# A change to a kernel

A Trainium2 kernel in Tile. Each change is traced through the code before it is run; then its result is given, and at the end why.

## The inputs

The reference program's inputs, by name, type and shape:

~~~text
x: float32 [2, 64, 1024]
ctx_4096: float32 [2, 1024, 1024]
L0_xattn_x1_scale: float32 [1]
L0_xattn_x1_zp: float32 [1]
L0_xattn_x2_scale: float32 [1]
L0_xattn_x2_zp: float32 [1]
L0_attn_in_proj_w: float32 [18560, 1024]
L0_attn_conv_w: float32 [10240, 1, 4]
L0_attn_conv_b: float32 [10240]
L0_attn_dt_bias: float32 [128]
L0_attn_A_log: float32 [128]
L0_attn_D: float32 [128]
L0_attn_norm_w: float32 [8192]
L0_attn_out_proj_w: float32 [1024, 8192]
L0_ffn_base_W: float32 [1024, 1024]
L0_ffn_router_W: float32 [8, 1024]
L0_ffn_lora_A: float32 [8, 1024, 16]
L0_ffn_lora_B: float32 [8, 16, 1024]
L1_xattn_W_lin1: float32 [128, 512]
L1_xattn_b_lin1: float32 [128]
L1_xattn_W_lin2: float32 [128, 512]
L1_xattn_b_lin2: float32 [128]
L1_xattn_W_conv1: float32 [64, 128]
L1_xattn_W_conv2: float32 [128, 128]
L1_xattn_W_conv3: float32 [64, 256]
L1_attn_weight: float32 [1024, 1024]
L1_attn_mask: int32 [1024, 1024]
L1_ffn_w12: float32 [2048, 1024]
L1_ffn_b12: float32 [2048]
L1_ffn_w3: float32 [1024, 1024]
L1_ffn_b3: float32 [1024]
~~~

## The kernel

This version passes the check below. Parts that the changes do not touch are left out, as marked.

~~~python
from contextlib import ExitStack
from itertools import chain
import numpy as np
import concourse.bass as bass
import concourse.tile as tile
from concourse import mybir
from concourse._compat import with_exitstack
F32 = mybir.dt.float32
F16 = mybir.dt.float16
BF16 = mybir.dt.bfloat16
I32 = mybir.dt.int32
AF = mybir.ActivationFunctionType
ALU = mybir.AluOpType
AX = mybir.AxisListType
PSUM = bass.MemoryType.PSUM
DRAM = bass.MemoryType.DRAM
P = 128
D = 1024
KC = D // P
NB = 2
S = 64
EPS = 1e-5
ROUND = 12582912.0
DIN = 8192
G = 8
NCHUNK = 145
CPG = 8
HPG = 16
NP = 1024
K = 10
NM = 4
TP = 3
QP = 4 * TP
SG = 48
NBK = SG // TP
LPAD = 8
NPP = 1032
CP = 36
CU = 3
NCU = -(-NPP // (CP * CU))
ENGINES = {mybir.EngineType.PE, mybir.EngineType.DVE, mybir.EngineType.Activation, mybir.EngineType.Pool}
WITH_SP = ENGINES | {mybir.EngineType.SP}
PERM1 = (2, 0, 3, 1)
PERM2 = (1, 3, 0, 2)
NEG = -1.0e30
C_ID, C_U, C_C, C_B32, C_MASK, C_IDX, C_REV = 0, 128, 256, 384, 512, 544, 552
C_W = 560
# ... lines 48 to 61 left out
def spread():
    c = np.zeros((3, CP, CP // QP, P), np.float32)
    for q in range(CP // QP):
        for r in range(P):
            if r % 32 < TP * K:
                c[:, QP * q + TP * (r // 32) + (r % 32) // K, q, r] = 1.0
    return c.reshape(3 * CP, CP // QP, P)
def shifted(t, extra, dims):
    return bass.AP(t.tensor, t.offset + extra, [list(t.ap[0])] + [list(d) for d in dims])
class Kernel:
    def __init__(self, ctx, tc, a, out):
        self.ctx, self.tc, self.nc, self.a, self.out = ctx, tc, tc.nc, a, out
        self.n = 0
    def nm(self, s):
        self.n += 1
        return f"{s}_{self.n}"
    def t(self, pool, shape, dt=F32, tag=None, bufs=None):
        kw = {} if bufs is None else {"bufs": bufs}
        return pool.tile(shape, dt, tag=tag, name=self.nm(tag), **kw)
    def consts(self):
        nc = self.nc
        self.cpool = self.ctx.enter_context(self.tc.tile_pool(name="consts", bufs=1))
# ... lines 84 to 102 left out
    def stats(self, pool, src):
        nc = self.nc
        p = src.shape[0]
        n = (src.shape[1] + 511) // 512
        st = self.t(pool, [P, n, 6], tag="ln_st")
        for j in range(n):
            nc.vector.bn_stats(st[:p, j, :], src[:, 512 * j:512 * (j + 1)])
        return self.rstd(pool, st[:p], p)
    def rstd(self, pool, st, p=P):
        nc = self.nc
        mv = self.t(pool, [P, 2], tag="ln_mv")
        nc.vector.bn_aggr(mv[:p], st)
        sd = self.t(pool, [P, 1], tag="ln_sd")
        nc.scalar.activation(sd[:p], mv[:p, 1:2], AF.Sqrt, bias=self.eps[:p], scale=1.0)
        r = self.t(pool, [P, 1], tag="ln_r")
        nc.vector.reciprocal(r[:p], sd[:p])
        return mv[:, 0:1], r
# ... lines 120 to 123 left out
        def guess():
            nc.vector.bn_aggr(mv, st)
            ts(t, mv[:, 1:2], EPS, None, ALU.add)
            nc.vector.tensor_scalar(ti, t.bitcast(I32), 1, None, ALU.logical_shift_right)
            ts(yi, ti, -1.0, float(0x5F3759DF), ALU.mult, ALU.add)
            nc.vector.tensor_copy(y, yi.bitcast(F32))
        def newton():
            u = self.t(pool, [P, 1], tag="nw_u")[:p]
            for _ in range(3):
                nc.vector.scalar_tensor_tensor(u, y, t, y, ALU.mult, ALU.mult)
                ts(u, u, -0.5, 1.5, ALU.mult, ALU.add)
                nc.vector.tensor_tensor(y, y, u, ALU.mult)
# ... lines 136 to 150 left out
    def filled(self, pt, n):
        for _ in range(n):
            self.nc.tensor.matmul(pt[:, 0:256], self.ident, self.cst[:, 0:256], start=True, stop=True)
    def transposed(self, pool, ps, h, tag="hT"):
        nc = self.nc
        hT = self.t(pool, [P, KC, P], tag=tag)
        for q in range(2):
            pt = self.t(ps, [P, 4, P], tag="misc")
            for j in range(4):
                nc.tensor.transpose(pt[:, j, :], h[:, (4 * q + j) * P:(4 * q + j + 1) * P], self.ident)
            if q == 0:
                nc.vector.tensor_copy(hT[:, 0:4, :], pt)
            else:
                nc.scalar.copy(hT[:, 4:8, :], pt)
        return hT
    def quant_attention(self, sb, wp, op, gp, rp, ps, pout, ppy):
# ... lines 167 to 170 left out
        def fetch(j):
            c = self.t(op, [P, 4, D], tag="ow") if j < 2 else self.t(wp, [P, 4, D], tag="w")
            for k in range(2):
                r = 512 * (j % 2) + 256 * k
                nc.sync.dma_start(c[:, 2 * k:2 * k + 2, :], a["ctx_4096"][j // 2, r:r + 256, :].rearrange("(k p) n -> p k n", p=P))
            halves.append(c)
        for j in range(4):
            fetch(j)
# ... lines 179 to 190 left out
        def scaled(v, which):
            nc.scalar.activation(v, v, AF.Identity, bias=sc[:, 2 * which + 1:2 * which + 2], scale=inv[:, 2 * which:2 * which + 1])
        def rounded(dst, v):
            nc.vector.tensor_scalar(v, v, ROUND, ROUND, ALU.add, ALU.max)
            nc.vector.tensor_scalar(dst, v, ROUND + 255.0, ROUND + 128.0, ALU.min, ALU.subtract)
# ... lines 196 to 201 left out
        def product(dst, b, kp, cq):
            r = slice(S * b, S * (b + 1))
            for k2 in range(2):
                kc = 2 * kp + k2
                for n in range(2):
                    nc.tensor.matmul(dst[r, n, :], ones16 if dst is pc else hT[:, kc, r], cq[:, k2, 512 * n:512 * (n + 1)],
                                     start=(kc == 0), stop=(kc == KC - 1))
# ... lines 209 to 211 left out
        for i in range(2 * 4):
# ... lines 213 to 224 left out
            product(pc, b, kp, cq)
            waiting.append((po, b, kp, cq))
            if i >= 1:
                while waiting:
# ... lines 229 to 243 left out
        def update(q, c):
            nc.vector.scalar_tensor_tensor(self.x[:, c], po[:, q, :], s12, self.x[:, c], ALU.mult, ALU.add)
# ... lines 246 to 261 left out
    def mamba(self):
        nc, tc, a = self.nc, self.tc, self.a
        with ExitStack() as es:
            pool = lambda n, b, **k: es.enter_context(tc.tile_pool(name=n, bufs=b, **k))
# ... lines 266 to 286 left out
            def side(n):
                for _ in range(n):
                    next(pieces, None)
            def settle():
                while late:
                    late.pop(0)()
            def project(first, n):
                w = self.t(wp, [P, 4, KC, P], tag="w")
                nc.sync.dma_start(w[:, :n], a["in_proj_w"][:, first:first + n])
                pt = self.t(pin, [P, 4, P], tag="pin")
                for c in range(n):
                    for kc in range(KC):
                        nc.tensor.matmul(pt[:, c, :], w[:, c, kc, :], hT[:, kc, :], start=(kc == 0), stop=(kc == KC - 1))
                return pt
            def conv(dst, pt, cc):
# ... lines 302 to 307 left out
                for c in range(4):
                    rv = raw[:, c, :].rearrange("p (b s) -> p b s", b=NB)
                    pv = pre[:, c, :].rearrange("p (b s) -> p b s", b=NB)
                    for s in range(1, 4):
                        nc.vector.scalar_tensor_tensor(pv[:, :, s:], rv[:, :, :S - s], convw[:, cc + c, 3 - s:4 - s], pv[:, :, s:], ALU.mult, ALU.add)
                late.append(lambda: nc.scalar.activation(dst, pre, AF.Silu))
            dtp = self.dtp
            pt = project(0, 1)
# ... lines 316 to 367 left out
            def turned(g, st):
                _, h0 = grp(g)
                xs = st["xs"] = self.t(gp, [P, CPG, P], tag="xs", bufs=1)
                for q in range(2):
                    pt = self.t(ps, [P, 4, P], tag="misc")
                    for j in range(4):
                        nc.tensor.transpose(pt[:, j, :], st["xc"][:, 4 * q + j, :], self.ident)
                    nc.vector.tensor_tensor(xs[:, 4 * q:4 * q + 4, :].rearrange("p c (t d) -> p (c t) d", t=2),
                                            pt.rearrange("p c (t d) -> p (c t) d", t=2),
                                            dtT[:, 0, h0 + 8 * q:h0 + 8 * q + 8].unsqueeze(2).to_broadcast([P, 8, 64]), ALU.mult)
            def mixed(g, st):
                py = st["py"] = self.t(ppy, [P, NB, CPG, S], tag="py")
                for c in range(CPG):
                    for b in range(NB):
                        r = slice(S * b, S * b + S)
                        for o in range(2):
                            nc.tensor.matmul(py[64 * o:64 * o + 64, b, c, :], st["xs"][r, c, 64 * o:64 * o + 64], st["mt"][r, 2 * c + o, :],
                                             start=True, stop=True, skip_group_check=True)
# ... lines 386 to 401 left out
            def rms(g, st):
                pv = self.t(ps, [P, 1], tag="misc")
                nc.tensor.matmul(pv, st["s2"], self.ones[:, 0:1], start=True, stop=True)
                sd = self.t(gp, [P, 1], tag="sd")
                nc.scalar.activation(sd, pv, AF.Sqrt, bias=self.eps, scale=1.0 / (CPG * P))
                st["rs"] = self.t(gp, [P, 1], tag="rs")
                nc.vector.reciprocal(st["rs"], sd)
            def out_half(g, st, q):
                if q == 0 and g == G - 1:
                    st["pq"] = [self.t(ppy, [P, 2, 512], tag="py")[:, 0, :], self.t(pout, [P, 2, 512], tag="po")[:, 0, :]]
                elif q == 0:
                    po = self.t(pout, [P, 2, 512], tag="po")
                    st["po"], st["pq"] = po, [po[:, n, :] for n in range(2)]
                ow = self.t(op, [P, 4, D], tag="ow")
                nc.sync.dma_start(ow, a["out_proj_w"][:, CPG * g + 4 * q:CPG * g + 4 * q + 4, :])
                pairs = [(c, n) for n in range(2) for c in range(4)] if g == G - 1 else [(c, n) for c in range(4) for n in range(2)]
                for c, n in pairs:
                    nc.tensor.matmul(st["pq"][n], st["xc"][:, 4 * q + c, :], ow[:, c, 512 * n:512 * n + 512],
                                     start=(q == 0 and c == 0), stop=(q == 1 and c == 3))
            def accumulate(g, st):
                pf = st["po"].rearrange("p a b -> p (a b)")
                if g == 0:
                    nc.vector.tensor_scalar(acc, pf, st["rs"], None, ALU.mult)
                else:
                    nc.vector.scalar_tensor_tensor(acc, pf, st["rs"], acc, ALU.mult, ALU.add)
            prev = None
            for g in range(G):
                cs, h0 = grp(g)
                st = dict(xc=self.t(gp, [P, CPG, P], tag="xc"), sg=self.t(gp, [P, CPG, P], tag="sg"), rl=[])
                for q in range(2):
                    rl = self.t(hp, [P, 8, S], tag="rl")
                    nc.gpsimd.tensor_tensor(rl, cm.unsqueeze(1).to_broadcast([P, 8, S]),
                                            dtT[:, 1, h0 + 8 * q:h0 + 8 * q + 8].unsqueeze(2).to_broadcast([P, 8, S]), ALU.mult)
                    st["rl"].append(rl)
                for q in range(2):
                    pt = project(17 + 16 * g + 4 * q, 4)
# ... lines 438 to 478 left out
            def update(q, c):
                nc.vector.scalar_tensor_tensor(self.x[:, c], prev["pq"][q], prev["rs"], self.x[:, c], ALU.mult, ALU.add)
# ... lines 481 to 490 left out
        def base(n, kcs):
            for kc in kcs:
                nc.tensor.matmul(po[n], hT[:, kc, :], self.w_base[n][:, kc, :], start=(kc == 0), stop=False)
        def lora(n):
            nc.tensor.matmul(po[n], midT, self.w_lb[:, 512 * n:512 * n + 512], start=False, stop=True)
# ... lines 496 to 504 left out
        def first_max(v, tag):
            m, oh, k = small(1, tag + "m"), small(8, tag + "o"), small(1, tag + "k")
            nc.vector.tensor_reduce(m, v, AX.X, ALU.max)
            nc.vector.scalar_tensor_tensor(oh, v, m, rev, ALU.is_equal, ALU.mult)
            nc.vector.tensor_reduce(k, oh, AX.X, ALU.max)
            nc.vector.tensor_scalar(oh, oh, k, None, ALU.is_equal)
            return m, oh
# ... lines 512 to 542 left out
    def point_ranks(self, sb, rp, ps, other):
        nc, a = self.nc, self.a
        self.place = self.t(self.cpool, [P, NB, NM, KC], I32, tag="place")
        V = nc.vector
# ... lines 547 to 556 left out
        def split(v, tag):
            h, l = col(tag + "h"), col(tag + "l")
            V.tensor_scalar(h, v, 4097.0, None, ALU.mult)
            V.tensor_tensor(l, h, v, ALU.subtract)
            V.tensor_tensor(h, h, l, ALU.subtract)
            V.tensor_tensor(l, v, h, ALU.subtract)
            return h, l
# ... lines 564 to 574 left out
        V.tensor_scalar(c6, c6, lo, s0, ALU.subtract, ALU.mult)
        fl, up = self.t(rp, [6, NP], tag="hi_r"), self.t(rp, [6, NP], tag="lo_r")
        V.tensor_scalar(fl, c6, ROUND, ROUND, ALU.add, ALU.subtract)
        V.tensor_tensor(up, fl, c6, ALU.is_gt)
        V.tensor_tensor(fl, fl, up, ALU.subtract)
        V.tensor_scalar(fl, fl, 0.0, 1023.0, ALU.max, ALU.min)
        yield
        yield
        pq = self.t(ps, [P, KC, 6], tag="misc")
        for c in range(KC):
            nc.tensor.transpose(pq[:, c, :], fl[:, c * P:(c + 1) * P], self.ident[:6, :6])
        X = self.t(sb, [P, 3, 2, 2, NB, KC], I32, tag="X")
        for v in range(2):
            for j in range(3):
                src = pq.rearrange("p c (b j) -> p b c j", b=NB)[:, :, :, (1 - j if v and j < 2 else j)]
                V.tensor_copy(X[:, j, 0, v], src)
        X = X.rearrange("p j k v b c -> p j k (v b c)")
        W = 2 * NB * KC
        ts = lambda o, i, s1, op, s2=None, op2=None: V.tensor_scalar(o, i, s1, s2, op, op2) if op2 else V.tensor_scalar(o, i, s1, None, op)
        tt = V.tensor_tensor
        AND, OR, XOR, SHL, SHR, SAR = (ALU.bitwise_and, ALU.bitwise_or, ALU.bitwise_xor, ALU.logical_shift_left,
                                       ALU.logical_shift_right, ALU.arith_shift_right)
        V.tensor_copy(X[:, :, 1, :], X[:, :, 0, :])
        H = [X[:, j, 1, :] for j in range(3)]
        iw = lambda tag: self.t(sb, [P, W], I32, tag=tag)
        m, d, u, w = iw("hm"), iw("hd"), iw("hu"), iw("hw")
        for k in range(9, 0, -1):
            low = (1 << k) - 1
            yield
            for i in range(3):
                ts(m, H[i], 31 - k, SHL, 31, SAR)
                if i == 0:
                    ts(u, m, low, AND)
                    tt(H[0], H[0], u, XOR)
                else:
                    tt(d, H[0], H[i], XOR)
                    tt(u, d, m, OR)
                    tt(w, u, m, XOR)
                    ts(u, u, low, AND)
                    ts(w, w, low, AND)
                    tt(H[0], H[0], u, XOR)
                    tt(H[i], H[i], w, XOR)
        yield
        tt(H[1], H[1], H[0], XOR)
        tt(H[2], H[2], H[1], XOR)
        ts(d, H[2], 1, SHR)
        for s in (1, 2, 4, 8):
            ts(u, d, s, SHR)
            tt(d, d, u, XOR)
        for i in range(3):
            tt(H[i], H[i], d, XOR)
        yield
        Y = self.t(sb, [P, 3, 2 * W], I32, tag="Y")
        XX = X.rearrange("p j k w -> p j (k w)")
        for s, mask in ((16, 0x030000FF), (8, 0x0300F00F), (4, 0x030C30C3), (2, 0x09249249)):
            ts(Y, XX, s, SHL)
            tt(Y, Y, XX, OR)
            ts(XX, Y, mask, AND)
        key = self.t(sb, [P, 2 * W], I32, tag="key")
        ts(key, XX[:, 0, :], 2, SHL)
        ts(Y[:, 0, :], XX[:, 1, :], 1, SHL)
        tt(key, key, Y[:, 0, :], OR)
        tt(key, key, XX[:, 2, :], OR)
        yield
        hl_i = self.t(sb, [P, 2, 2 * W], I32, tag="hl_i")
        ts(hl_i[:, 0, :], key, 10, SHR)
        ts(hl_i[:, 1, :], key, 1023, AND, 10, SHL)
        idx = self.t(sb, [P, KC], I32, tag="idx")
        V.tensor_copy(idx, self.cst[:, C_IDX:C_IDX + KC])
        lo3 = hl_i[:, 1, :].rearrange("p (w c) -> p w c", c=KC)
        tt(lo3, lo3, idx.unsqueeze(1).to_broadcast([P, 2 * W // KC, KC]), OR)
        hl = self.t(sb, [P, 2, 2 * W], tag="hl")
        V.tensor_copy(hl, hl_i)
        V.tensor_scalar(hl[:, 0, :], hl[:, 0, :], 1048576.0, None, ALU.mult)
        yield
        yield
        pk = self.t(ps, [P, P], tag="misc")
        nc.tensor.transpose(pk, hl.rearrange("p a w -> p (a w)"), self.ident)
        hlT = self.t(sb, [P, P], tag="hlT")
        V.tensor_copy(hlT, pk)
        rows = self.t(self.dram, [2, NM, NB, NP], tag="rows")
        yield
        nc.scalar.dma_start(rows.rearrange("a m b (c p) -> (a m b c) p", p=P), hlT)
        neg = self.t(sb, [P, 2 * W], tag="neg")
        V.tensor_scalar(neg, hl[:, 1, :], -1.0, None, ALU.mult)
        tables, loaded = [], []
        def fetch(mm, b):
            hi_r, lo_r = self.t(rp, [P, NP], tag="hi_r"), self.t(rp, [P, NP], tag="lo_r")
            nc.scalar.dma_start(hi_r, rows[0, mm, b, :].partition_broadcast(P))
            nc.scalar.dma_start(lo_r, rows[1, mm, b, :].partition_broadcast(P))
            loaded.append((hi_r, lo_r))
        def scatter(k, c):
            g, rank, place = tables[k]
            nc.gpsimd.indirect_dma_start(out=place[:, :], out_offset=bass.IndirectOffsetOnAxis(ap=rank[:, c:c + 1], axis=0),
                                         in_=self.cst[:, C_IDX + c:C_IDX + c + 1], in_offset=None)
        order = [(mm, b) for mm in range(NM) for b in range(NB)]
        yield
        fetch(*order[0])
        yield
        for j, (mm, b) in enumerate(order):
            hi_r, lo_r = loaded.pop(0)
            sums = self.t(sb, [P, KC], tag="sums", bufs=2)
            for c in range(KC):
                yield
                if c == 2 and j + 1 < len(order):
                    fetch(*order[j + 1])
                cc = (mm * NB + b) * KC + c
                df = self.t(rp, [P, NP], tag="df")
                V.scalar_tensor_tensor(df, hi_r, hl[:, 0, cc:cc + 1], lo_r, ALU.subtract, ALU.add)
                nc.scalar.activation(df, df, AF.Sign, bias=neg[:, cc:cc + 1], scale=1.0, accum_out=sums[:, c:c + 1])
                if j >= 4:
                    scatter(c % 4, 2 * (j - 4) + c // 4)
            rank = self.t(sb, [P, KC], I32, tag="rank", bufs=8)
            V.tensor_scalar(rank, sums, -0.5, 0.5 * (NP - 1), ALU.mult, ALU.add)
            tables.append((b * NM + mm, rank, self.t(self.dram, [NP, 1], tag=f"place{b}{mm}")))
        for k in range(4 * KC):
            if k % 3 == 0:
                yield
                next(other, None)
            scatter(4 + k % 4, k // 4)
        yield
        for _ in other:
            yield
        pl = self.t(sb, [NB * NM * KC, P], tag="hlT")
        def fetch_places(pl=pl, tables=tables):
            for g, rank, place in tables:
                nc.sync.dma_start(pl[KC * g:KC * g + KC, :], place.rearrange("(g p) a -> g (p a)", p=P))
        def turn_places(ps, pl=pl):
            pt = self.t(ps, [P, NB * NM * KC], tag="misc")
            nc.tensor.transpose(pt, pl, self.ident[0:64, 0:64])
            V.tensor_copy(self.place.rearrange("p b m c -> p (b m c)"), pt)
        self.fetch_places, self.turn_places = fetch_places, turn_places
    def fused_weights(self, layer, rp, gp, pin):
        nc, a = self.nc, self.a
        o = 64 * layer
        buf = self.t(rp, [P, NP], tag="lo_r")
        wl, wc, wv = buf[:, 0:2 * P].rearrange("p (h n) -> p h n", h=2), buf[:, 2 * P:2 * P + 260].rearrange("p (m c) -> p m c", m=NM), buf[:, 520:520 + o]
        nc.vector.memset(wc[:, :, 64:65], 0.0)
        nc.sync.dma_start(wl, a[f"W_lin{layer}_n"])
        nc.sync.dma_start(wc[:, :, 0:64], a[f"W_lin{layer}_c"])
        nc.sync.dma_start(wc[:, 0, 64:65], a[f"b_lin{layer}"].unsqueeze(1))
        nc.sync.dma_start(wv, a[f"W_conv{layer}"])
        return self.fused_pieces(layer, wl, wc, wv, gp, pin)
    def fused_pieces(self, layer, wl, wc, wv, gp, pin):
        nc, o = self.nc, 64 * layer
        wz, wctr = self.gw[layer]
        pt = self.t(pin, [P, 512], tag="pin")
        pz = pt[:, 0:2 * o].rearrange("p (h n) -> p h n", h=2)
        for hp in range(2):
            nc.tensor.matmul(pz[:, hp, :], wl[:, hp, :], wv, start=True, stop=True)
        for m in range(NM):
            nc.tensor.matmul(pt[:65, 2 * o:3 * o], wc[:, m, :], wv, start=(m == 0), stop=(m == NM - 1))
        yield
        rest = self.t(gp, [P, 2, o], tag="cpre")
        nc.vector.tensor_copy(rest, pz)
        for j in range(3):
            nc.vector.tensor_copy(wz[j], rest)
            if j < 2:
                nc.vector.tensor_tensor(rest, rest, wz[j], ALU.subtract)
        nc.vector.tensor_copy(wctr, pt[:65, 2 * o:3 * o])
        yield
    def neighbours(self, ph, perm, start):
        nc, ps, layer, b = self.nc, self.g_ps, ph["layer"], ph["b"]
        o = 64 * layer
        plan = []
        def begin():
            f = ph["f"] = ph["f"] if layer == 1 else ph["first"]["out"]
            if start:
                fT = self.t(self.g_feat, [P, KC, 64], tag="fT", bufs=1)
                pt = self.t(ps, [P, KC, 64], tag="misc")
                for c in range(KC):
                    nc.tensor.transpose(pt[:, c, :], f[:, c * P:(c + 1) * P], self.ident[0:64, 0:64])
                ph["fT"] = fT, pt
        def begin1():
            f = ph["f"]
            if start:
                fT, pt = ph.pop("fT")
                nc.vector.tensor_copy(fT, pt)
                ph["src"] = self.t(self.g_dram, [NP, 64], tag=f"src{layer}{b}")
                nc.sync.dma_start(ph["src"].rearrange("(c p) f -> p c f", p=P), fT)
                ph["rows"] = self.t(self.g_dram, [64, NP], tag=f"rows{layer}{b}")
                nc.sync.dma_start(ph["rows"], f)
            ph["cen"], ph["win"] = self.cen[ph["k"] % 2], self.win[ph["k"] % 2]
            if not start:
                for q in range(2):
                    for hp in range(2):
                        pt = self.t(ps, [P, 512], tag="misc")
                        nc.tensor.matmul(pt, self.own[:, P * hp:P * hp + P], ph["f"][:, 512 * q:512 * q + 512], start=True, stop=True)
                        (nc.vector.tensor_copy if hp else nc.scalar.copy)(ph["cen"][:, hp, 512 * q:512 * q + 512], pt)
                return
            rows = ph["rows"]
            rv = rows.rearrange("(hp h c) n -> h c hp n", hp=2, h=2)
            for r in range(8):
                nc.sync.dma_start(ph["cen"][16 * r:16 * r + 16, :, :NP], rv[r // 4])
        def begin2():
            half = ph["half"] = self.t(self.g_feat, [64, NP], F16, tag="half", bufs=1)
            nc.scalar.copy(half, ph["f"])
            ph["ct1"] = self.t(self.g_feat, [CP * CU, NCU, 3, o], BF16, tag="ct1", bufs=1)
        def begin3():
            nc.scalar.copy(self.ctr[0:64, :NP], ph["half"])
        plan += [(start - 15, begin), (start - 14.5, begin1), (start - 14, begin2), (start - 13, begin3)]
        def centre(c0, n):
            w = CP * CU
            def work():
                pt = self.t(ps, [P, 8 // layer, o], tag="misc")
                for c in range(n):
                    nc.tensor.matmul(pt[:w, c, :], self.ctr[:, (c0 + c) * w:(c0 + c) * w + w], self.gw[layer][1], start=True, stop=True)
                ph["pt"] = pt
            def first():
                nc.scalar.copy(ph["ct1"][:, c0:c0 + n, 0, :], ph["pt"][:w, :n])
            def rest():
                pt, ct = ph["pt"], ph["ct1"]
                rest = ph["rest"] = self.t(self.g_feat, [w, 8 // layer, o], tag="crest", bufs=1)
                nc.vector.tensor_tensor(rest[:, :n], pt[:w, :n], ct[:, c0:c0 + n, 0, :], ALU.subtract)
            def second():
                nc.scalar.copy(ph["ct1"][:, c0:c0 + n, 1, :], ph["rest"][:, :n])
            def third():
                ct, rest = ph["ct1"], ph["rest"]
                nc.vector.tensor_tensor(ct[:, c0:c0 + n, 2, :], rest[:, :n], ct[:, c0:c0 + n, 1, :], ALU.subtract)
            return [work, first, rest, second, third]
        for j, c0 in enumerate(range(0, NCU, 8 // layer)):
            for k, w in enumerate(centre(c0, min(8 // layer, NCU - c0))):
                plan.append((start - 12 + 2 * j + k / 2 if start else -3.9 + 0.2 * j + 0.04 * k, w))
        def stack():
            ct = ph["ct"] = self.t(self.g_feat, [3 * CP, NCU, CU, o], BF16, tag="ct", bufs=2)
            for j in range(3):
                for u in range(CU):
                    nc.sync.dma_start(ct[CP * j:CP * j + CP, :, u, :], ph["ct1"][CP * u:CP * u + CP, :, j, :])
        plan.append((start - 5.5 if start else -1, stack))
        def gather(c, m):
            def work():
                if m == 0:
                    ph[c] = self.t(self.g_feat, [P, NM, 64], tag="sl", bufs=3)
                k = self.place[:, b, perm[m], c:c + 1]
                nc.gpsimd.indirect_dma_start(out=ph[c][:, m, :], out_offset=None, in_=ph["src"][:, :],
                                             in_offset=bass.IndirectOffsetOnAxis(ap=k, axis=0))
            return work
        def place(c):
            def rows():
                pm = ph["pm"] = self.t(self.g_feat, [P, 4, NM, 16], tag="pm", bufs=2)
                nc.scalar.copy(pm, ph[c].rearrange("p m (h f) -> p h m f", h=4))
            def turn():
                pm, pt = ph["pm"], self.t(ps, [P, 2, P], tag="misc")
                for hp in range(2):
                    nc.tensor.transpose(pt[:, hp, :], pm[:, 2 * hp:2 * hp + 2].rearrange("p h m f -> p (h m f)"), self.ident)
                ph["placed"] = pt
            def put():
                win = ph["win"].rearrange("p n a -> p a n")
                nc.scalar.copy(win[:, :, LPAD + P * c:LPAD + P * c + P], ph["placed"])
                if c == 0:
                    head = ph["head"] = self.t(self.g_feat, [P, 2, 2 * TP, K], tag="head", bufs=1)
                    nc.scalar.copy(head, win[:, :, LPAD:LPAD + K].unsqueeze(2).to_broadcast([P, 2, 2 * TP, K]))
                    for i in range(4):
                        nc.scalar.copy(head[:, :, i, i + 6:], win[:, :, LPAD + i + 5:LPAD + i + 6].to_broadcast([P, 2, K - 6 - i]))
                if c == KC - 1:
                    e = LPAD + NP
                    nc.scalar.copy(win[:, :, e:e + 4], win[:, :, e - 1:e].to_broadcast([P, 2, 4]))
            return rows, turn, put
        lead = 8 if start else 7
        for c in range(KC):
            for m in range(NM):
                g = NM * c + m
                t = start - lead + g * 2 // 3
                plan.append((t - (0.25 if g % 3 == 1 else 0.5) * (t >= 0), gather(c, m)))
            later = 0.5 * (g % 3 == 1)
            for k, w in zip((0.5 + later, 1 + later, 1.5 + later) if start or c > 1 else (1, 1, 1) if c == 0 else (2, 2, 2.5), place(c)):
                plan.append((t + k, w))
        return sorted(plan, key=lambda x: x[0])
    def edges(self, it):
        nc, x, win, cen, i0, nb = self.nc, it["x"], it["ph"]["win"], it["ph"]["cen"], it["i0"], it["nb"]
        xv = x[:, :, 0:nb, 0:TP * K].rearrange("p a r (n k) -> p a r n k", k=K)
        r0 = 0 if i0 else 2
        i1 = i0 + TP * r0
        over = shifted(win, 2 * (LPAD + i1 - 5), [[1, 2], [2 * TP, nb - r0], [2, TP], [2, K]])
        mid = shifted(cen, i1, [[NPP, 2], [TP, nb - r0], [1, TP], [0, K]])
        nc.gpsimd.tensor_tensor(xv[:, :, r0:nb], over, mid, ALU.subtract)
        if r0:
            over = it["ph"]["head"].rearrange("p a (r n) k -> p a r n k", n=TP)
            mid = shifted(cen, 0, [[NPP, 2], [TP, r0], [1, TP], [0, K]])
            nc.gpsimd.tensor_tensor(xv[:, :, 0:r0], over, mid, ALU.subtract)
    def apart(self, it, h2):
        nc, nb = self.nc, it["nb"]
        r = slice(64 * h2, 64 * h2 + 64)
        dst, src = it["xz"][r, :, 0:nb, h2, :], it["x"][r, :, 0:nb, :]
        if h2 and (it["layer"] == 2 or it["first"] and it["b"] == 0):
            nc.vector.tensor_copy(dst, src)
        else:
            nc.scalar.copy(dst, src)
    def scores(self, it):
        nc, x, xz, nb = self.nc, it["x"], it["xz"], it["nb"]
        sc = it["sc"] = self.t(self.g_pa, [P, NBK, 32], tag="sc")[:, 0:nb]
        nc.tensor.matmul(sc, self.ident16, self.mask16.unsqueeze(1).to_broadcast([P, nb, 32]), start=True, stop=False, skip_group_check=True)
        for k in range(nb):
            for hp in range(2):
                nc.tensor.matmul(sc[64 * hp:64 * hp + 64, k, :], xz[:, hp, k].rearrange("p a j -> p (a j)"), x[:, hp, k, :], start=False, stop=(it["layer"] == 2), skip_group_check=True)
    def maxima(self, it):
        nc, nb, sc = self.nc, it["nb"], it["sc"]
        mx = it["mx"] = self.t(self.g_a, [P, NBK], BF16, tag="mx")[:, 0:nb]
        nc.vector.tensor_reduce(mx, sc, AX.X, ALU.max)
        e = it["e"] = self.t(self.g_a, [P, NBK, 32], tag="e")[:, 0:nb]
        if it["layer"] == 2:
            nc.vector.tensor_tensor(e, sc, mx.unsqueeze(2).to_broadcast([P, nb, 32]), ALU.subtract)
    def exponentials(self, it):
        nc, nb, e = self.nc, it["nb"], it["e"]
        if it["layer"] == 1:
            nc.tensor.matmul(it["sc"], self.nident16, it["mx"].unsqueeze(2).to_broadcast([P, nb, 32]), start=False, stop=True, skip_group_check=True)
        nc.scalar.activation(e, it["sc"] if it["layer"] == 1 else e, AF.Exp, scale=0.125)
    def normalize(self, it):
        nc, nb, e = self.nc, it["nb"], it["e"]
        z = self.t(self.g_a, [P, NBK], tag="z")[:, 0:nb]
        nc.vector.tensor_reduce(z, e, AX.X, ALU.add)
        nc.vector.reciprocal(z, z)
        nc.gpsimd.tensor_tensor(e, e, z.unsqueeze(2).to_broadcast([P, nb, 32]), ALU.mult)
    def turn(self, it):
        at = it["at"] = self.t(self.g_a, [P, NBK, 32], tag="at")[:, 0:it["nb"]]
        self.nc.vector.transpose(at.rearrange("p b j -> p (b j)"), it["e"].rearrange("p b j -> p (b j)"))
    def weighted(self, it):
        nc, xz, nb, layer = self.nc, it["xz"], it["nb"], it["layer"]
        wz, _ = self.gw[layer]
        if layer == 1:
            u = self.t(self.g_a, [P, 2, NBK, 32], tag="u", bufs=2)
            it["u"] = u.rearrange("p a b o -> p b a o")
            for ob in range(2):
                pu = self.t(self.g_ps, [P, NBK, 32], tag="misc")[:, 0:nb]
                for j in range(3):
                    for h in range(4):
                        nc.tensor.matmul(pu[32 * h:32 * h + 32], wz[:, j, h // 2, h % 2, 32 * ob:32 * ob + 32], it["x"][:, h // 2, 0:nb, :],
                                         start=(j == 0), stop=(j == 2), skip_group_check=True)
                it["pu"].append((u[:, ob, 0:nb], pu))
            return
        u = it["u"] = self.t(self.g_a, [P, NBK, 64 * layer], tag="u", bufs=2)
        kb = 8 // layer
        for k0 in range(0, nb, kb):
            pu = self.t(self.g_ps, [P, kb, 64 * layer], tag="misc")
            for k in range(kb):
                for j in range(3):
                    for hp in range(2):
                        nc.tensor.matmul(pu[64 * hp:64 * hp + 64, k, :], xz[:, hp, k0 + k].rearrange("p a j -> p (a j)"), wz[j][:, hp, :],
                                         start=(j == 0), stop=(j == 2), skip_group_check=True)
            nc.scalar.copy(u[:, k0:k0 + kb], pu)
    def turn_u(self, it):
        for u, pu in it["pu"]:
            self.nc.vector.transpose(u.rearrange("p b j -> p (b j)"), pu.rearrange("p b j -> p (b j)"))
    def attend(self, it):
        nc, o, i0 = self.nc, 64 * it["layer"], it["i0"]
        nq = it["nb"] // 4
        op = self.t(self.g_po, [P, 4, o], tag="op")
        ct = it["ph"]["ct"].rearrange("p a b o -> p (a b) o")
        for q in range(nq):
            c, e = divmod(i0 // QP + q, CP // QP)
            nc.tensor.matmul(op[:, q, :], self.spread[:, e, :], ct[:, c, :], start=(q == 0), stop=False, skip_group_check=True)
        for q in range(nq):
            for r in range(4):
                nc.tensor.matmul(op[32 * r:32 * r + 32, q, :], it["at"][:, 4 * q + r, :], it["u"][:, 4 * q + r, :], start=False, stop=True, skip_group_check=True)
        oT = it["oT"] = self.t(self.g_a, [P, 4, o], tag="oT")
        nc.scalar.copy(oT[:, :nq], op[:, :nq])
    def back(self, it):
        nc, o, nq = self.nc, 64 * it["layer"], it["nb"] // 4
        w = P // o
        pt = it["pt"] = self.t(self.g_pt, [P, 4, 4, 32], tag="pt")
        for q in range(nq // w):
            nc.tensor.transpose(pt[:, q].rearrange("p b i -> p (b i)"), it["oT"][:, w * q:w * q + w, :].rearrange("p a o -> p (a o)"), self.ident)
    def collect(self, it):
        nc, o, pt, n = self.nc, 64 * it["layer"], it["pt"], it["n"]
        nq = it["nb"] // 4
        w = P // o
        st, hm, s = it["st"], it["hm"], it["s"]
        if n == SG:
            v = pt[:, :nq // w].rearrange("p q b i -> p (q b) i")[:, :, 0:TP * K]
            nc.vector.bn_stats(st[:, s, :], v)
            g0 = it["i0"] // QP // w
            nc.vector.tensor_reduce(hm[:, g0:g0 + nq // w, :].rearrange("p g (b t) -> p (g b) t", t=TP), v.rearrange("p b (t k) -> p b t k", k=K), AX.X, ALU.max)
        else:
            for a in range(w):
                r, g0 = slice(o * a, o * a + o), it["i0"] // QP // w
                left = n if w == 1 else min(QP, n - QP * a)
                pts = [(q, k, min(TP, left - QP * q - TP * k)) for q in range(nq // w) for k in range(4) if left - QP * q - TP * k > 0]
                full = [p for p in pts if p[2] == TP]
                v = pt[r].rearrange("p q b i -> p (q b) i")
                nf = len(full)
                nc.vector.bn_stats(st[r, s, :], v[:, 0:nf, 0:TP * K])
                hv = hm[r, g0:g0 + nq // w, :].rearrange("p g n -> p (g n)")
                nc.vector.tensor_reduce(hv[:, 0:TP * nf].rearrange("p (b t) -> p b t", t=TP), v[:, 0:nf, 0:TP * K].rearrange("p b (t k) -> p b t k", k=K), AX.X, ALU.max)
                if nf < len(pts):
                    m = pts[nf][2]
                    nc.vector.bn_stats(st[r, s + 1, :], v[:, nf, 0:m * K])
                    nc.vector.tensor_reduce(hv[:, TP * nf:TP * nf + m], v[:, nf, 0:m * K].rearrange("p (t k) -> p t k", k=K), AX.X, ALU.max)
        it.clear()
    def norm_lrelu(self, dst, src, mean, r):
        nc = self.nc
        nc.vector.tensor_scalar(dst, src, mean, r, ALU.subtract, ALU.mult)
        nc.vector.scalar_tensor_tensor(dst, dst, 0.2, dst, ALU.mult, ALU.max)
    def finish(self, ph):
        nc = self.nc
        hm, st, ns = ph["hm"], ph["st"], len(ph["sets"])
        if ph["layer"] == 2:
            f = hm.rearrange("p g n -> p (g n)")[:, :NP]
            if ph["b"] == NB - 1:
                mean, r = self.rstd(self.g_hm, st)
                nc.vector.tensor_scalar(f, f, mean, r, ALU.subtract, ALU.mult)
                return self.lrelu(f, ph)
            mean, r, guess, newton = self.rstd_v(self.g_hm, st, P)
            return [guess, newton, lambda: nc.vector.tensor_scalar(f, f, mean, r, ALU.subtract, ALU.mult), lambda: self.lrelu(f, ph)]
        lo, hi = slice(0, 64), slice(64, P)
        sa = self.t(self.g_hm, [64, 2 * ns + 1, 6], tag="sta")
        f = self.t(self.g_hm, [64, NPP], tag=f"f1{ph['b']}")
        fv = f[:, 0:NPP].rearrange("p (g a n) -> p g a n", a=2, n=QP)
        ng = NP // (2 * QP)
        left = NP - 2 * QP * ng
        mean, r, guess, newton = self.rstd_v(self.g_hm, sa, 64)
        off = self.t(self.g_hm, [64, 1], tag="nw_off")
        def measure():
            nc.vector.tensor_copy(sa[:, 0:ns, :], st[lo, 0:ns, :])
            nc.vector.tensor_copy(sa[:, ns:, :], st[hi, :, :])
            guess()
        def steps():
            newton()
            nc.vector.tensor_scalar(off, mean, r, -1.0, ALU.mult, ALU.mult)
        def even():
            for v, n in ((fv[:, 0:ng, 0, :], ng), (fv[:, ng, 0, :], None)):
                nc.scalar.activation(v, hm[lo, 0:n, :] if n else hm[lo, ng, :], AF.Identity, bias=off, scale=r)
        def odd():
            nc.scalar.activation(fv[:, 0:ng, 1, :], hm[hi, 0:ng, :], AF.Identity, bias=off, scale=r)
            nc.scalar.activation(fv[:, ng, 1, 0:left - QP], hm[hi, ng, 0:left - QP], AF.Identity, bias=off, scale=r)
        def both():
            even()
            odd()
        return [measure, steps, both, lambda: self.lrelu(f[:, 0:NP], ph)]
    def lrelu(self, f, ph):
        self.nc.vector.scalar_tensor_tensor(f, f, 0.2, f, ALU.mult, ALU.max)
        ph["out"] = f
    def point_cloud(self):
        nc, tc, a = self.nc, self.tc, self.a
        with ExitStack() as es:
            pool = lambda n, b, **k: (self.ctx if k.get("space") is PSUM else es).enter_context(tc.tile_pool(name=n, bufs=b, **k))
# ... lines 1010 to 1055 left out
            for layer in (1, 2):
                for b in range(NB):
                    ph = dict(layer=layer, b=b, sets=sets, k=len(phases))
                    ph["st"] = self.t(self.g_hm, [P, len(sets) + 1, 6], tag="st", bufs=2)
                    ph["hm"] = self.t(self.g_hm, [P, 43, QP] if layer == 1 else [P, 86, QP], tag=f"hm{layer}", bufs=2)
                    phases.append(ph)
                    for s, (i0, n) in enumerate(sets):
                        items.append(dict(ph=ph, layer=layer, b=b, s=s, i0=i0, n=n, nb=-(-n // (2 * QP)) * 8, st=ph["st"], hm=ph["hm"], first=(s == 0), last=(s == len(sets) - 1)))
            ns, last = len(sets), len(items)
            for b in range(NB):
                phases[b]["f"] = f0[b]
                phases[2 + b]["first"] = phases[b]
            phases[0].update(src=src)
            plan = [e for p, ph in enumerate(phases) for e in self.neighbours(ph, PERM1 if p < 2 else PERM2, ns * p)]
            plan.append((2, lambda: nc.scalar.copy(f0[1], feats[64:P])))
            plan += [(3 * ns + 2 - KC + j + 9 * (j >= KC), w) for j, w in enumerate(self.masked_weight())]
            plan = sorted(plan, key=lambda e: e[0])
            at = lambda i: items[i] if 0 <= i < last else None
            def todo(i):
                while plan and plan[0][0] <= i:
                    plan.pop(0)[1]()
            todo(-3)
            self.filled(self.t(self.g_pt, [P, 512], tag="pt"), 6)
# ... lines 1079 to 1091 left out
            def edge(i):
                it = at(i)
                if it:
                    it["pu"] = []
                    it["x"], it["xz"] = x16[i % len(x16)], xz[i % len(xz)]
                    self.edges(it)
            def iteration(i):
# ... lines 1099 to 1105 left out
                if at(i - 4):
# ... lines 1107 to 1109 left out
                    if end:
                        work = self.finish(ph)
                        if work:
                            plan.extend((i + k, w) for k, w in enumerate(work))
                            plan.sort(key=lambda e: e[0])
                if at(i - 1):
                    self.exponentials(at(i - 1))
# ... lines 1117 to 1135 left out
            def part(q, r, w, v, start=False, stop=False):
                nc.tensor.matmul(po[q][r, :], w, v[:, 512 * q:512 * q + 512], start=start, stop=stop, skip_group_check=True)
# ... lines 1138 to 1170 left out
    def mask_blocks(self, rp, ps):
# ... lines 1172 to 1175 left out
        def fetch(kc):
            mk = self.t(rp, [P, D], I32, tag="df")
            nc.scalar.dma_start(mk, a["L1_attn_mask"][:, kc, :])
            masks.append(mk)
        fetch(0)
        yield
# ... lines 1182 to 1189 left out
    def masked_weight(self):
        nc, a = self.nc, self.a
        self.w_attn = self.t(self.g_win, [P, KC, D], tag="w_attn", bufs=1)
        def mask(kc):
            def work():
                w = self.w_attn[:, kc, :].rearrange("p (n j) -> p n j", j=32)
                nc.gpsimd.tensor_tensor(w, w, self.on[:, 32 * kc:32 * kc + 32].unsqueeze(2).to_broadcast([P, 32, 32]), ALU.mult)
            return work
        def load(kc):
            return lambda: nc.sync.dma_start(self.w_attn[:, kc, :], a["L1_attn_weight"][:, kc, :])
        return [load(kc) for kc in range(KC)] + [mask(kc) for kc in range(KC)]
    def biased(self, j):
        self.nc.tensor.matmul(self.p12[j], self.ident[0:4, j:j + 1].to_broadcast([4, P]), self.bias, start=True, stop=False)
    def masked_linear_and_ffn(self):
        nc, tc, a = self.nc, self.tc, self.a
        with ExitStack() as es:
            sb = es.enter_context(tc.tile_pool(name="l_sb", bufs=1))
# ... lines 1207 to 1213 left out
            def product(po, hT, w, n, kcs, biased):
                for kc in kcs:
                    nc.tensor.matmul(po, hT[kc // 4][:, kc % 4, :], half(w[:, kc, :], n), start=(kc == 0 and not biased), stop=(kc == KC - 1))
            def turn(v, n):
                pt = self.t(self.g_po, [P, 4, P], tag="op")
                for j in range(4):
                    nc.tensor.transpose(pt[:, j, :], v[:, (4 * n + j) * P:(4 * n + j + 1) * P], self.ident)
                hT = self.t(sb, [P, 4, P], tag=f"hT{n}", bufs=2)
                if n == 0:
                    nc.vector.tensor_copy(hT, pt)
                else:
                    nc.scalar.copy(hT, pt)
                return hT
            def normed(st):
                mean, r = self.rstd(sb, st)
                h = self.t(sb, [P, D], tag="h")
                hT = []
                for n in range(2):
                    nc.vector.tensor_scalar(half(h, n), half(self.x, n), mean, r, ALU.subtract, ALU.mult)
                for n in range(2):
                    hT.append(turn(h, n))
                return hT
            p12, po = self.p12, self.lo
# ... lines 1237 to 1257 left out
            for n in range(2):
                product(po[n], aT, w_3, n, range(4), False)
            aT.append(turn(act, 1))
            for n in range(2):
                product(po[n], aT, w_3, n, range(4, KC), False)
# ... lines 1263 to 1265 left out
    def run(self):
        self.consts()
        self.dram = self.ctx.enter_context(self.tc.tile_pool(name="k_dram", bufs=1, space=DRAM))
        self.mamba()
        with self.tc.tile_pool(name="g_win", bufs=2) as self.g_win:
            self.point_cloud()
            self.masked_linear_and_ffn()
@with_exitstack
def tile_kernel(ctx: ExitStack, tc: tile.TileContext, a, out):
    Kernel(ctx, tc, a, out).run()
def laid_out(inp):
# ... lines 1277 to 1286 left out
    r["norm_w"] = ch(f["L0_attn_norm_w"])
    r["dt_params"] = np.stack([f["L0_attn_dt_bias"], f["L0_attn_A_log"]], axis=1)
    r["D"] = f["L0_attn_D"]
    r["out_proj_w"] = f["L0_attn_out_proj_w"].T.reshape(64, P, D).transpose(1, 0, 2)
# ... lines 1291 to 1306 left out
def kernel(**inputs):
    import concourse.bacc as bacc
    from concourse.bass_utils import run_bass_kernel_spmd
    arrays = laid_out(inputs)
    nc = bacc.Bacc("TRN2", target_bir_lowering=False, num_devices=1)
    args = {k: nc.dram_tensor(f"in_{k}", v.shape, mybir.dt.from_np(v.dtype), kind="ExternalInput").ap() for k, v in arrays.items()}
    out = nc.dram_tensor("out_0", (NB, S, D), F32, kind="ExternalOutput").ap()
    with tile.TileContext(nc) as tc:
        tile_kernel(tc, args, out)
    r = run_bass_kernel_spmd(nc, [{f"in_{k}": v for k, v in arrays.items()}], core_ids=[0])
    return r.results[0]["out_0"]
~~~

## The check

Each version is built for the chip and then run in the instruction-level simulator with its race detector on. The run must end, and the outputs must be finite and agree with the reference within bounds. A version can fail by a data race, a semaphore race, a deadlock, NaN or inf, wrong values, a read of memory that it has not written, or a refusal by the build. The simulator fills memory that was never written with NaN and refuses most reads of bytes that still belong to an earlier tile. Tile gives a tile its slot at its first write; tiles of one tag take their slots in the order in which the code first writes them, while other ready work may be reordered; a deadlock over slots is found when the kernel is built. The race detector takes semaphore waits and drains, with what follows from them, as order. Queue order serves between TensorE's matmuls and transposes, except in the row-tile case below; on another engine it does not order a compute instruction's write after an earlier compute instruction's read, whatever the distance. It also counts as data races, when nothing orders them, two engines on one PSUM bank and 32-partition quadrant, reads included; two matmuls from different row tiles of one tiling mode into one bank and quadrant; and two Pool instructions in which different Q7 cores both read or both write the same 16 partitions, the cores being counted from each operand's start partition. A wait on an engine's compute instruction covers its earlier compute instructions. Most reads of SBUF or PSUM bytes last written under another tensor's name are refused, padding included.

## Change 1, to the kernel above

~~~diff
--- before.py
+++ after.py
@@ -772,7 +772,7 @@
             ph["ct1"] = self.t(self.g_feat, [CP * CU, NCU, 3, o], BF16, tag="ct1", bufs=1)
         def begin3():
             nc.scalar.copy(self.ctr[0:64, :NP], ph["half"])
-        plan += [(start - 15, begin), (start - 14.5, begin1), (start - 14, begin2), (start - 13, begin3)]
+        plan += [(start - 15, begin), (start - 14.5, begin1), (start - 14 if start else -2, begin2), (start - 13 if start else -1.5, begin3)]
         def centre(c0, n):
             w = CP * CU
             def work():
@@ -794,13 +794,13 @@
             return [work, first, rest, second, third]
         for j, c0 in enumerate(range(0, NCU, 8 // layer)):
             for k, w in enumerate(centre(c0, min(8 // layer, NCU - c0))):
-                plan.append((start - 12 + 2 * j + k / 2 if start else -3.9 + 0.2 * j + 0.04 * k, w))
+                plan.append((start - 12 + 2 * j + k / 2 if start else (-1, -0.5, 0, 0, 0.5)[k] + 0.01 * j, w))
         def stack():
             ct = ph["ct"] = self.t(self.g_feat, [3 * CP, NCU, CU, o], BF16, tag="ct", bufs=2)
             for j in range(3):
                 for u in range(CU):
                     nc.sync.dma_start(ct[CP * j:CP * j + CP, :, u, :], ph["ct1"][CP * u:CP * u + CP, :, j, :])
-        plan.append((start - 5.5 if start else -1, stack))
+        plan.append((start - 5.5 if start else 0.9, stack))
         def gather(c, m):
             def work():
                 if m == 0:
~~~

### Trace

1. The diff, in order.
 - Hunk 1: in `neighbours`, `begin2` moves from `start - 14` to -2 and `begin3` from `start - 13` to -1.5, only where `start` is 0. Buffers: `half`, the `ct1` allocation, rows 0:64 of `self.ctr`.
 - Hunk 2, first line: for `start` 0 the five `centre` pieces get keys `(-1, -0.5, 0, 0, 0.5)[k] + 0.01 * j` in place of `-3.9 + 0.2 * j + 0.04 * k`. Buffers: a PSUM tile of tag "misc", `ct1`, `crest`.
 - Hunk 2, last line: for `start` 0, `stack` moves from -1 to 0.9 (`ct1` to `ct` by DMA).

2. Which phase is affected? The call is `self.neighbours(ph, ..., ns * p)`, so `start` is 0 only for p = 0, the phase with layer 1, b = 0. Later phases keep their keys.

3. Does `begin2` still precede its users? The plan is sorted and `todo` pops in key order, so the keys fix the tracing order whatever the omitted `iteration` calls are. `begin` (-15) sets `ph["f"]`, `begin2` (-2) writes `half` and names `ct1`, and `begin3` (-1.5) writes `self.ctr`. The first `work` (-1) reads `self.ctr` afterwards. Hunk 1 keeps producer before consumer.

4. How many groups does `centre` have? `NCU = -(-1032 // 108)` = 10, and `8 // layer` = 8. `range(0, 10, 8)` gives c0 = 0 with n = 8 (j = 0) and c0 = 8 with n = 2 (j = 1).

5. Old keys: j = 0 used -3.90, -3.86, -3.82, -3.78, -3.74, and j = 1 used -3.70 to -3.54. Each group finished all five pieces before the next began, so one `ph["pt"]` and one `ph["rest"]` sufficed.

6. New keys, sorted: work0 -1.00, work1 -0.99, first0 -0.50, first1 -0.49, rest0 0.00, second0 0.00, rest1 0.01, second1 0.01, third0 0.50, third1 0.51. Rest and second of one j tie, but the sort is stable and they were appended in that order. The groups now interleave.

7. Does each group keep its own PSUM tile through this? `work` ends with `ph["pt"] = pt`, a single dictionary key for the phase. `first` reads `ph["pt"][:w, :n]` when it is called, not when `centre` built it. By -0.50, work1 has replaced the entry, so first0 gets work1's tile, not work0's.

8. Which bytes does work1's tile hold? It is `[P, 8, 64]` fp32, 2048 bytes, one bank. Its loop `for c in range(n)` has n = 2, so matmuls write `pt[:108, 0:2, :]`, bytes 0 to 511 of each partition. first0 has n = 8 and copies `pt[:108, 0:8, :]`, bytes 0 to 2047. Bytes 512 to 2047 were never written under this tile. No other printed line holds this tile or writes it.
 A matmul with `start=True` does not supply them either: the Trainium skill's PSUM page says it clears written-bits over the bank, not data, and unwritten bytes keep their old contents.

9. What is in those bytes? "misc" tiles have used this pool before, for instance in `begin`, in `place(0).turn`, and possibly work0 itself. The bytes then belong to an earlier tile, or, on an untouched slot, are unwritten. Both are refused reads under the check. The number of "misc" buffers is not printed, but either case has the same ending.

10. The same slip recurs. rest0 reads `pt[:w, :8]` of work1's tile again. rest1 replaces `ph["rest"]`, after writing only two columns of its `crest` tile, and third0 reads `rest[:, :8]` from it. work0's tile has no reader, so ct columns 0 to 7 would be wrong even if reading were allowed.

11. `stack` at 0.9 follows third1 at 0.51, so the DMA reads `ct1` after its writers. When `attend` first reads `ct` lies in the omitted part of `iteration`.

12. Could a slot cycle stop the build first? At -1 come work0 and, by the stable sort, rows and turn of c = 1; then work1 at -0.99, and put of c = 1 at -0.5. work0's tile has no reader and can be released after its matmuls. The readers of work1's tile, up to rest1 at 0.01, wait for no later "misc" tile. No printed cycle appears, though the pool depth is unseen.

13. Weighing: the read in first0 is fixed by the order of tracing and happens on every schedule, before any value could reach an output. Semaphores would order it correctly after the two matmuls, so no race is involved. The forecast is a refused read of PSUM bytes that this tile never wrote, with wrong values or NaN only behind it.

Verdict before the run: it reads memory that it has not written, or goes out of bounds (chance of passing: 2 in 100).

### Result

The version read memory that it had not written, or went out of bounds.

~~~text
RuntimeError: Attempt to read data for psum tensor misc_595_4101 (id: 133) accessed memory that's potentially conflicting with
  - misc_575_3998 (line 80, id: 126)
  - misc_581_4026 (line 80, id: 129)
~~~

## Trying a fix

Steps 7 to 9 found it: `misc_595_4101` is likely work1's tile, read whole by `first0`; `misc_575_3998` and `misc_581_4026` are earlier tiles whose bytes remain there. Each group must finish before the next replaces `ph["pt"]` and `ph["rest"]`; ordering by keys needs no second `crest` slot.

~~~diff
--- before.py
+++ after.py
@@ -795,5 +795,5 @@
         for j, c0 in enumerate(range(0, NCU, 8 // layer)):
             for k, w in enumerate(centre(c0, min(8 // layer, NCU - c0))):
-                plan.append((start - 12 + 2 * j + k / 2 if start else (-1, -0.5, 0, 0, 0.5)[k] + 0.01 * j, w))
+                plan.append((start - 12 + 2 * j + k / 2 if start else (-1, -0.5, 0, 0, 0.5)[k] if j == 0 else 0.6 + 0.04 * k, w))
         def stack():
             ct = ph["ct"] = self.t(self.g_feat, [3 * CP, NCU, CU, o], BF16, tag="ct", bufs=2)
~~~

Group 0 keeps the delayed keys and ends at 0.5; group 1 runs from 0.6 to 0.76, before `stack` at 0.9. Each piece then finds its own group's tiles, and `crest` with one slot is free before `rest1` writes it. No space is added. The remaining risk lies in the left-out part of `iteration`: `attend` must come after `stack`, and the later "misc" tile must fit the pool's order. Both look likely. Chance of passing: 88 in 100.

The patched version passed the check.

The run confirms that finishing the first group at 0.5, before the second starts at 0.6, cures the fault; the version was not run on a chip. The interleaved order of the two groups in the plan is given up; the delay is kept. "Each group must finish" is too strong: the second `work` need only follow the first `rest`, and the second `rest` the first `third`. The forecast's view of `attend` and of the pool's order guessed at left-out lines.

## Why change 1 failed

The deciding rule is the check's: most reads of SBUF or PSUM bytes last written under another tensor's name are refused, and the copy in `first0` is such a read. Before the change nothing but the plan's keys protected these lines: the dictionary entries belong to the phase, not to a group, and the closures look them up when they run.

A chip would be harmed: it would copy stale PSUM values, which the Trainium skill's PSUM page says are kept where a matmul does not write, and the first group's real products would never be read (not run).

The trace in hindsight. Step 7 decided it, and step 8's counts hold: 2 × 64 × 4 = 512 bytes written, 2048 read.

Step 9 has one false example: "for instance in `begin`". With `start` 0 its `if start:` skips the "misc" tile; in that phase `begin1` allocates four, and `turn` more. Step 9's open choice between old and untouched bytes is settled: the message names two earlier tiles.

Step 12 left the pool depth open; the build did get past slot allocation. Step 10 turns one order round: `rest` sets `ph["rest"]` first and writes the two columns after, which leaves its finding as it was. Step 10's second fault, `ph["rest"]` replaced before the first group's `third`, is absent from the patched version, where that `third` runs at 0.5, ahead of the second `rest` at 0.68.

To carry over. When a change to sort keys interleaves pieces of two groups, list the pieces in sorted order and check each shared dictionary entry, such as `ph["pt"]`, for a second writer between its first writer and that writer's last reader.
